# A change to a kernel

A Trainium2 kernel in raw Bass. Each change is traced through the code before it is run; then its result is given, and at the end why.

## The inputs

The reference program's inputs, by name, type and shape:

~~~text
dense_ctx: float32 [1024, 16]
ids: int32 [1024, 39]
tbl_0: float32 [12500, 16]
tbl_1: float32 [12500, 16]
tbl_2: float32 [125000, 16]
tbl_3: float32 [12500, 16]
tbl_4: float32 [1000, 16]
tbl_5: float32 [1250, 16]
tbl_6: float32 [1250, 16]
tbl_7: float32 [12500, 16]
tbl_8: float32 [1250, 16]
tbl_9: float32 [12500, 16]
tbl_10: float32 [125000, 16]
tbl_11: float32 [125000, 16]
tbl_12: float32 [12500, 16]
tbl_13: float32 [1000, 16]
tbl_14: float32 [125000, 16]
tbl_15: float32 [125000, 16]
tbl_16: float32 [125000, 16]
tbl_17: float32 [1000, 16]
tbl_18: float32 [125000, 16]
tbl_19: float32 [1250, 16]
tbl_20: float32 [1250, 16]
tbl_21: float32 [12500, 16]
tbl_22: float32 [1000, 16]
tbl_23: float32 [1000, 16]
tbl_24: float32 [1000, 16]
tbl_25: float32 [1000, 16]
tbl_26: float32 [12500, 16]
tbl_27: float32 [125000, 16]
tbl_28: float32 [1250, 16]
tbl_29: float32 [125000, 16]
tbl_30: float32 [1000, 16]
tbl_31: float32 [1250, 16]
tbl_32: float32 [1000, 16]
tbl_33: float32 [12500, 16]
tbl_34: float32 [12500, 16]
tbl_35: float32 [12500, 16]
tbl_36: float32 [1250, 16]
tbl_37: float32 [1250, 16]
tbl_38: float32 [125000, 16]
W_top1: float32 [400, 512]
b_top1: float32 [512]
W_top2: float32 [512, 256]
b_top2: float32 [256]
W_top3: float32 [256, 1]
L0_rec_f0: float32 [1521, 128]
L0_rec_f1: float32 [4992, 128]
L0_rec_f2: float32 [4992, 128]
~~~

## The kernel

This version passes the check below.

~~~python
import concourse.bass as bass
from concourse import mybir
from contextlib import ExitStack
FP32 = mybir.dt.float32
F32R = mybir.dt.float32r
I32 = mybir.dt.int32
ALU = mybir.AluOpType
ACT = mybir.ActivationFunctionType
AX = mybir.AxisListType
B, F, D, H = 1024, 39, 16, 128
N1, N2, ND = 512, 256, 16
P = 128
BLK_B = P // D
TILE_B = 4 * BLK_B
QUADS = B // P
TILES, BLOCKS = 4, 16
COLS = 4 * P
REP = 3
ONE = REP * F
ROW = ONE + 1
FX = F + 1
KPART = REP * F
SHIFTS = F // 2 + 1
PAIRK = (SHIFTS + REP - 1) // REP
LAST_ROWS = (SHIFTS - REP * (PAIRK - 1)) * F
XT_ROWS = 2 * F
PIECES = 10
A_PIECES = [0, 2, 4, 6, 8]
D_PIECES = [1, 3, 5, 7, 9]
D_OPS = sum(min(4, F - 4 * q) for q in D_PIECES)
PARTS = 4 * len(A_PIECES)
WARM_UP = 20
TREE = 3
BANKS = 5
S_T = [14, 20, 30, 30]
S_PAIR = [3 + 4 * k for k in range(PAIRK)]
S_HIGH = [x + 1 for x in S_PAIR]
S_LOW = [x + 2 for x in S_PAIR]
S_SUM = [x + 7 for x in S_PAIR]
S_G = [2, 12, 22, 32]
S_G_FIRST = [2, 12, 22, 38]
L3_STEP = 3
S_L3 = range(25, 25 + F // L3_STEP)
S_L3_COPY = 38
S_H1 = range(41, 41 + N1 // P)
S_RELU1 = range(45, 47)
S_H2 = range(50, 50 + N2 // P)
S_RELU2 = 52
S_Y = 55
G_LAG = 3
Q_HALVE, Q_FINISH = 7, 8
def rows_of(k):
    return KPART if k < PAIRK - 1 else LAST_ROWS
GATHER_BLOCKS = 14
EARLY = 7
AHEAD = 24
S_ROWS = [8, 10, 12]
def cin_kernel(nc, t, tables, out):
    ctx = ExitStack()
    with ctx:
        def sb(name, shape, dt=FP32):
            return ctx.enter_context(nc.sbuf_tensor(name, shape, dt))
        def bank(name):
            return ctx.enter_context(nc.psum_tensor(name, [P, 512], FP32))
        def sem(name):
            return ctx.enter_context(nc.semaphore(name))
        ident = sb("ident", [P, P])
        blockmask = sb("blockmask", [P, BLK_B])
        w0_hi = sb("w0_hi", [KPART, PAIRK, H], F32R)
        w0_lo = sb("w0_lo", [KPART, PAIRK, H], F32R)
        w1_hi = sb("w1_hi", [P, F * H], F32R)
        w1_lo = sb("w1_lo", [P, F * H], F32R)
        w2 = sb("w2", [P, F, H])
        wt1 = sb("wt1", [P, 3, N1])
        wt1_dense = sb("wt1_dense", [ND, N1])
        wt2 = sb("wt2", [P, N1 // P, N2])
        wt3 = sb("wt3", [P, N2 // P])
        bt1 = sb("bt1", [P, N1 // P])
        bt2 = sb("bt2", [P, N2 // P])
        dense = sb("dense", [ND, B])
        ids = sb("ids", [P, QUADS, F], I32)
        emb = sb("emb", [P, F, D])
        emb_rows = sb("emb_rows", [P, D, ROW])
        x_cols = [sb(f"x_cols{i}", [P, 4, ROW]) for i in range(TILES)]
        x_rep = [sb(f"x_rep{i}", [KPART, COLS]) for i in range(2)]
        partners = [sb(f"partners{i}", [KPART, PAIRK, COLS]) for i in range(2)]
        pairs = [sb(f"pairs{i}", [KPART, COLS]) for i in range(2)]
        pairs_hi = [sb(f"pairs_hi{i}", [KPART, COLS], F32R) for i in range(2)]
        pairs_lo = [sb(f"pairs_lo{i}", [KPART, COLS], F32R) for i in range(2)]
        cur1_hi = [sb(f"cur1_hi{i}", [P, COLS], F32R) for i in range(2)]
        cur1_lo = [sb(f"cur1_lo{i}", [P, COLS], F32R) for i in range(2)]
        parts = [sb(f"parts{i}", [P, PARTS, H]) for i in range(2)]
        tails = [sb(f"tails{i}", [P, 4, H]) for i in range(2)]
        cur2 = [sb(f"cur2_{i}", [P, H]) for i in range(2)]
        x_diag = [sb(f"x_diag{i}", [P, FX, BLK_B]) for i in range(2)]
        G = sb("G", [P, TILES, FX, TILE_B])
        sum1 = sb("sum1", [P, B])
        h1 = sb("h1", [P, N1 // P, P])
        h2 = sb("h2", [P, N2 // P, P])
        sum2, sum3 = h2[:, 0, :], h2[:, 1, :]
        y = sum1[0:1, :]
        pieces = [bank(f"pieces{i}") for i in range(BANKS)]
        xbank = bank("xbank")
        cur1_bank = bank("cur1_bank")
        gbank = bank("gbank")
        h_sums = [xbank[:, m * P:(m + 1) * P] for m in range(N1 // P)]
        h1_last = [pieces[m][:, 0:P] for m in range(N1 // P)]
        h2_last = [pieces[4][:, m * P:(m + 1) * P] for m in range(N2 // P)]
        w0_raw = partners[1][:, 0:2, :].rearrange("p j c -> p (j c)")[:, 0:PAIRK * H].rearrange(
            "p (k m) -> p k m", m=H)
        w0_swapped = partners[1][:, 2:4, :].rearrange("p j c -> p (j c)")[:, 0:PAIRK * H].rearrange(
            "p (k m) -> p k m", m=H)
        w1_raw = [(parts[i][:, 0:n, :], slice(i * PARTS * H, (i * PARTS + n) * H))
                  for i, n in ((0, PARTS), (1, F - PARTS))]
        shift_rows = G[0:F].rearrange("p t f b -> p (t f b)")[:, 0:PAIRK * KPART].rearrange(
            "p (k r) -> p k r", r=KPART)
        x_wide = t["x_wide"]
        const_loaded = sem("const_loaded")
        w0_loaded = sem("w0_loaded")
        w1_loaded = sem("w1_loaded")
        top_loaded = sem("top_loaded")
        ids_loaded = sem("ids_loaded")
        zeros_set = sem("zeros_set")
        w0_summed = sem("w0_summed")
        w0_hi_ready = sem("w0_hi_ready")
        w0_lo_ready = sem("w0_lo_ready")
        w1_hi_ready = sem("w1_hi_ready")
        w1_lo_ready = sem("w1_lo_ready")
        gathered = sem("gathered")
        rows_copied = sem("rows_copied")
        ones_set = sem("ones_set")
        x_loaded = [sem(f"x_loaded{i}") for i in range(TILES)]
        transposed = sem("transposed")
        x_rep_ready = sem("x_rep_ready")
        first_partners = sem("first_partners")
        wide_stored = sem("wide_stored")
        partners_loaded = [sem(f"partners_loaded{i}") for i in range(2)]
        pairs_ready = sem("pairs_ready")
        pairs_hi_ready = sem("pairs_hi_ready")
        pairs_lo_ready = sem("pairs_lo_ready")
        pairs_used = sem("pairs_used")
        cur1_hi_ready = sem("cur1_hi_ready")
        cur1_lo_ready = sem("cur1_lo_ready")
        sum1_ready = sem("sum1_ready")
        l2d_ready = sem("l2d_ready")
        l2a_ready = sem("l2a_ready")
        acc_done = sem("acc_done")
        prod_done = sem("prod_done")
        tree_done = sem("tree_done")
        halved = sem("halved")
        cur2_ready = sem("cur2_ready")
        x_diag_ready = sem("x_diag_ready")
        g_ready = sem("g_ready")
        g_copied = sem("g_copied")
        l3_ready = sem("l3_ready")
        l3_copied = sem("l3_copied")
        h1_ready = sem("h1_ready")
        h1_copied = sem("h1_copied")
        h2_ready = sem("h2_ready")
        h2_copied = sem("h2_copied")
        y_ready = sem("y_ready")
        y_copied = sem("y_copied")
        out_stored = sem("out_stored")
        block = ctx.enter_context(nc.Block())
        def wait(eng, s, value):
            if not isinstance(value, int) or value > 0:
                eng.wait_ge(s, value)
        def value(eng, v):
            if not isinstance(v, int):
                eng.compute_val(v)
            return v
        def over_quads(eng, quad):
            quad(0, True, False)
            with eng.Fori(1, QUADS - 1) as u:
                quad(u, False, False)
            quad(QUADS - 1, False, True)
        @block.sync
        def _(sp):
            sp.dma_start(ids[:], t["ids"].rearrange("(u p) f -> p u f", p=P)).then_inc(ids_loaded, 16)
            for part, cols in w1_raw:
                sp.dma_start(part, t["w1"][cols, :].rearrange("(f g) m -> g f m", g=H)).then_inc(w1_loaded, 16)
            sp.dma_start(ident[:], t["ident"]).then_inc(const_loaded, 16)
            sp.dma_start(blockmask[:], t["blockmask"]).then_inc(const_loaded, 16)
            sp.dma_start(shift_rows, t["shift_rows"]).then_inc(const_loaded, 16)
            whole = KPART * (PAIRK - 1)
            sp.dma_start(w0_raw[:, 0:PAIRK - 1, :],
                         t["w0"][0:whole, :].rearrange("(k p) m -> p k m", p=KPART)).then_inc(w0_loaded, 16)
            sp.dma_start(w0_raw[0:LAST_ROWS, PAIRK - 1, :], t["w0"][whole:, :]).then_inc(w0_loaded, 16)
            sp.dma_start(w0_swapped[F:KPART, 0, :], t["w0_swapped"][0:KPART - F, :]).then_inc(w0_loaded, 16)
            sp.dma_start(w0_swapped[:, 1:PAIRK - 1, :], t["w0_swapped"][KPART - F:whole - F, :].rearrange(
                "(k p) m -> p k m", p=KPART)).then_inc(w0_loaded, 16)
            sp.dma_start(w0_swapped[0:LAST_ROWS, PAIRK - 1, :], t["w0_swapped"][whole - F:, :]
                         ).then_inc(w0_loaded, 16)
            sp.dma_start(w2[:], t["w2"].rearrange("(f g) m -> g f m", g=H)).then_inc(top_loaded, 16)
            sp.dma_start(wt1[:], t["wt1"][0:3 * P, :].rearrange("(k p) n -> p k n", p=P)).then_inc(top_loaded, 16)
            sp.dma_start(wt1_dense[:], t["wt1"][3 * P:3 * P + ND, :]).then_inc(top_loaded, 16)
            sp.dma_start(wt2[:], t["wt2"].rearrange("(k p) n -> p k n", p=P)).then_inc(top_loaded, 16)
            sp.dma_start(wt3[:], t["wt3"]).then_inc(top_loaded, 16)
            sp.dma_start(bt1[:], t["bt1"]).then_inc(top_loaded, 16)
            sp.dma_start(bt2[:], t["bt2"]).then_inc(top_loaded, 16)
            sp.dma_start(dense[:], t["dense"]).then_inc(top_loaded, 16)
            def load_tile(u, i):
                copied = value(sp, u + 1)
                diag_used = value(sp, (u - 1) * BLOCKS + 4 * (i + 1))
                weighed = value(sp, ((u - 1) * BLOCKS + 4 * (i + 1)) * len(A_PIECES))
                wait(sp, x_diag_ready, diag_used)
                wait(sp, prod_done, weighed)
                wait(sp, rows_copied, copied)
                for j in range(4):
                    first = i * TILE_B + j * BLK_B
                    sp.dma_start(x_cols[i][:, j, :], emb_rows[first:first + BLK_B]).then_inc(x_loaded[i], 16)
            def spread_tile(tile, i):
                copied, stored = value(sp, tile + 1), value(sp, tile * 16)
                used = value(sp, (tile - 1) * PAIRK)
                sp.wait_ge(x_rep_ready, copied)
                sp.dma_start(x_wide[bass.ds(tile, 1), :, :].rearrange("o r c -> (o r) c"), x_rep[i % 2][0:XT_ROWS, :]
                             ).then_inc(wide_stored, 16)
                wait(sp, pairs_ready, used)
                sp.wait_ge(wide_stored, stored)
                for r in range(REP):
                    steps = len(range(r, SHIFTS, REP))
                    first = x_wide[bass.ds(tile, 1), r:r + F, :].rearrange("o r c -> (o r) c")
                    src = bass.AP(first.tensor, first.offset, [[COLS, F], [REP * COLS, steps], [1, COLS]])
                    sp.dma_start(partners[i % 2][r * F:(r + 1) * F, 0:steps, :], src
                                 ).then_inc(partners_loaded[i % 2], 16)
            load_tile(0, 0)
            load_tile(0, 1)
            sp.wait_ge(w0_lo_ready, 1)
            spread_tile(1, 1)
            def quad(u, first, last):
                load_tile(u, 2)
                spread_tile(u * TILES + 2, 2)
                load_tile(u, 3)
                spread_tile(u * TILES + 3, 3)
                if not last:
                    load_tile(u + 1, 0)
                    load_tile(u + 1, 1)
                    spread_tile((u + 1) * TILES, 0)
                    spread_tile((u + 1) * TILES + 1, 1)
            over_quads(sp, quad)
            sp.wait_ge(y_copied, QUADS)
            sp.dma_start(out, y).then_inc(out_stored, 16)
            sp.wait_ge(out_stored, 16)
        @block.gpsimd
        def _(pool):
            def gather(u, f):
                pool.indirect_dma_start(
                    emb[:, f, :], None, tables[f],
                    bass.IndirectOffsetOnAxis(ap=next_ids[:, f:f + 1], axis=0)).then_inc(gathered, 16)
            def add_parts(u, n):
                g, v, out4 = u * BLOCKS + n, parts[n % 2], tails[n % 2]
                pool.wait_ge(prod_done, (g + 1) * len(A_PIECES))
                pool.wait_ge(acc_done, (g + 1) * D_OPS)
                pool.tensor_tensor(v[:, 0:8], v[:, 0:8], v[:, 8:16], ALU.add).then_inc(tree_done, 1)
                pool.wait_ge(tree_done, g * TREE + 1)
                pool.tensor_tensor(v[:, 0:4], v[:, 0:4], v[:, 4:8], ALU.add).then_inc(tree_done, 1)
                wait(pool, cur2_ready, g - 1)
                pool.wait_ge(tree_done, g * TREE + 2)
                pool.tensor_tensor(out4[:], v[:, 0:4], v[:, 16:20], ALU.add).then_inc(tree_done, 1)
            def make_x_diag(u, n):
                g = u * BLOCKS + n
                wait(pool, g_ready, g - 1)
                x = x_cols[n // 4][:, n % 4, ONE - F:ONE + 1]
                pool.tensor_tensor(x_diag[n % 2][:], x.unsqueeze(2).to_broadcast([P, FX, BLK_B]),
                                   blockmask[:].unsqueeze(1).to_broadcast([P, FX, BLK_B]), ALU.mult
                                   ).then_inc(x_diag_ready, 1)
            next_ids = sb("next_ids", [P, F], I32)
            ids_moved = sem("ids_moved")
            def move_ids(u):
                pool.tensor_copy(next_ids[:], ids[:, u, :]).then_inc(ids_moved, 1)
                pool.wait_ge(ids_moved, u + 1)
            pool.memset(emb_rows[:, :, ONE:ONE + 1], 1.0).then_inc(ones_set, 1)
            pool.wait_ge(ids_loaded, 16)
            move_ids(0)
            for f in range(F):
                gather(0, f)
            pool.wait_ge(gathered, F * 16)
            pool.wait_ge(rows_copied, 1)
            move_ids(1)
            for f in range(AHEAD):
                gather(1, f)
            def quad(u, first, last):
                for n in range(0 if first else -EARLY, BLOCKS - EARLY):
                    k = n + EARLY
                    if first:
                        shares = range(min(F, AHEAD + 2 * n), min(F, AHEAD + 2 * n + 2))
                    elif k > 0 and not last:
                        shares = range(min(F, F * (k - 1) // GATHER_BLOCKS), min(F, F * k // GATHER_BLOCKS))
                    else:
                        shares = ()
                    for f in shares:
                        gather(u + 1, f)
                    add_parts(u, n)
                    if k == 0 and not last:
                        pool.wait_ge(gathered, (u + 1) * F * 16)
                        pool.wait_ge(rows_copied, u + 1)
                        move_ids(u + 1)
                    make_x_diag(u, n)
            pool.wait_ge(const_loaded, 3 * 16)
            over_quads(pool, quad)
            for n in range(BLOCKS - EARLY, BLOCKS - 1):
                add_parts(QUADS - 1, n)
                make_x_diag(QUADS - 1, n)
            make_x_diag(QUADS - 1, BLOCKS - 1)
        @block.scalar
        def _(act):
            def copy_rows(u, r):
                if r == 0:
                    act.wait_ge(gathered, (u + 1) * F * 16)
                    for i in range(TILES):
                        wait(act, x_loaded[i], u * 4 * 16)
                last = nc.scalar.activation(emb_rows[:, :, r * F:(r + 1) * F], emb[:].rearrange("p f d -> p d f"),
                                            ACT.Copy)
                if r == REP - 1:
                    last.then_inc(rows_copied, 1)
            def weigh_piece(u, n, q):
                g, i = u * BLOCKS + n, A_PIECES.index(q)
                k = g * len(A_PIECES) + i
                if i == 0:
                    wait(act, tree_done, (g - 1) * TREE)
                    act.wait_ge(x_loaded[n // 4], (u + 1) * 4 * 16)
                act.wait_ge(l2a_ready, k + 1)
                src = pieces[(n * PIECES + q) % BANKS]
                for r in range(4):
                    f = 4 * q + r
                    last = nc.scalar.activation(parts[n % 2][:, 4 * i + r, :], src[:, r * H:(r + 1) * H], ACT.Copy,
                                                scale=x_cols[n // 4][:, n % 4, f:f + 1])
                last.then_inc(prod_done, 1)
            def copy_x_rep(tile, i):
                act.wait_ge(transposed, tile + 1)
                wait(act, pairs_ready, (tile - 1) * PAIRK)
                wait(act, wide_stored, (tile - 2) * 16)
                nc.scalar.activation(x_rep[i % 2][:], xbank[0:KPART, :], ACT.Copy).then_inc(x_rep_ready, 1)
            def take_pairs_high(tile, i, k):
                g, buf, rows = tile * PAIRK + k, (i * PAIRK + k) % 2, rows_of(k)
                act.wait_ge(pairs_ready, g + 1)
                wait(act, pairs_used, g - 1)
                nc.scalar.activation(pairs_hi[buf][0:rows, :], pairs[buf][0:rows, :], ACT.Copy
                                     ).then_inc(pairs_hi_ready, 1)
            def copy_cur1_hi(tile, i):
                act.wait_ge(pairs_used, (tile + 1) * PAIRK)
                wait(act, l2d_ready, (tile - 1) * 4 * len(D_PIECES))
                nc.scalar.activation(cur1_hi[i % 2][:], cur1_bank[:], ACT.Copy).then_inc(cur1_hi_ready, 1)
            def copy_g(u, n):
                g = u * BLOCKS + n
                act.wait_ge(g_ready, g + 1)
                if n == 0:
                    wait(act, l3_copied, u)
                dst = G[:, n // 4, :, (n % 4) * BLK_B:(n % 4 + 1) * BLK_B]
                nc.scalar.activation(dst, gbank[:, 0:FX * BLK_B].rearrange("p (f b) -> p f b", b=BLK_B),
                                     ACT.Copy).then_inc(g_copied, 1)
            def copy_l3(u):
                act.wait_ge(l3_ready, u + 1)
                wait(act, y_ready, u)
                nc.scalar.activation(sum2.rearrange("p (t b) -> p t b", b=TILE_B), G[:, :, F, :], ACT.Copy)
                nc.scalar.activation(sum3, xbank[:, 0:P], ACT.Copy).then_inc(l3_copied, 1)
            def relu1(u, half, sums=h_sums):
                act.wait_ge(h1_ready, u + 1)
                wait(act, h2_ready, u)
                for m in range(half * N1 // P // 2, (half + 1) * N1 // P // 2):
                    last = nc.scalar.activation(h1[:, m, :], sums[m], ACT.Relu,
                                                bias=bt1[:, m:m + 1])
                last.then_inc(h1_copied, 1)
            def relu2(u, sums=h_sums):
                act.wait_ge(h2_ready, u + 1)
                act.wait_ge(h1_ready, u + 1)
                for m in range(N2 // P):
                    last = nc.scalar.activation(h2[:, m, :], sums[m], ACT.Relu,
                                                bias=bt2[:, m:m + 1])
                last.then_inc(h2_copied, 1)
            def copy_y(u):
                act.wait_ge(y_ready, u + 1)
                nc.scalar.activation(sum1[0:1, bass.ds(u * P, P)], xbank[0:1, 0:P], ACT.Copy).then_inc(y_copied, 1)
            act.wait_ge(w1_loaded, 2 * 16)
            for part, cols in w1_raw:
                last = nc.scalar.activation(w1_hi[:, cols], part.rearrange("p f m -> p (f m)"), ACT.Copy)
            last.then_inc(w1_hi_ready, 1)
            act.wait_ge(w0_summed, 1)
            nc.scalar.activation(w0_hi[:, 0:PAIRK - 1, :], w0_raw[:, 0:PAIRK - 1, :], ACT.Copy)
            nc.scalar.activation(w0_hi[0:LAST_ROWS, PAIRK - 1, :], w0_raw[0:LAST_ROWS, PAIRK - 1, :], ACT.Copy
                                 ).then_inc(w0_hi_ready, 1)
            act.wait_ge(ones_set, 1)
            for r in range(REP):
                copy_rows(0, r)
            copy_x_rep(0, 0)
            copy_x_rep(1, 1)
            for k in range(PAIRK):
                take_pairs_high(0, 0, k)
            copy_cur1_hi(0, 0)
            act.wait_ge(w1_lo_ready, 1)
            act.wait_ge(top_loaded, 8 * 16)
            def quad(u, first, last):
                for i in range(TILES):
                    tile, more = u * TILES + i, not (last and i == TILES - 1)
                    for s in range(4 * PIECES):
                        n, q = 4 * i + s // PIECES, s % PIECES
                        if q in A_PIECES:
                            weigh_piece(u, n, q)
                        if more and s in S_HIGH:
                            take_pairs_high(tile + 1, i + 1, S_HIGH.index(s))
                        if s == S_T[i] + 1 and not (last and i >= TILES - 2):
                            copy_x_rep(tile + 2, i + 2)
                        if s - 1 in (S_G_FIRST if i == 0 else S_G):
                            if n >= G_LAG:
                                copy_g(u, n - G_LAG)
                            elif not first:
                                copy_g(u - 1, BLOCKS + n - G_LAG)
                        at = 4 * PIECES * i + s
                        if not first:
                            if at == S_L3_COPY:
                                copy_l3(u - 1)
                            if at in S_RELU1:
                                relu1(u - 1, S_RELU1.index(at))
                            if at == S_RELU2:
                                relu2(u - 1)
                            if at - 1 == S_Y:
                                copy_y(u - 1)
                        if i == 2 and s in S_ROWS and not last:
                            copy_rows(u + 1, S_ROWS.index(s))
                        if more and s == S_SUM[-1] + 1:
                            copy_cur1_hi(tile + 1, i + 1)
            over_quads(act, quad)
            u = QUADS - 1
            for n in range(BLOCKS - G_LAG, BLOCKS):
                copy_g(u, n)
            copy_l3(u)
            relu1(u, 0, h1_last)
            relu1(u, 1, h1_last)
            relu2(u, h2_last)
            copy_y(u)
        @block.vector
        def _(dve):
            def sum_piece(u, n, q):
                g, i = u * BLOCKS + n, D_PIECES.index(q)
                if i == 0:
                    dve.wait_ge(prod_done, g * len(A_PIECES) + 1)
                dve.wait_ge(l2d_ready, g * len(D_PIECES) + i + 1)
                src = pieces[(n * PIECES + q) % BANKS]
                for r in range(min(4, F - 4 * q)):
                    f, e = 4 * q + r, 4 * i + r
                    acc = parts[n % 2][:, r, :]
                    if i > 0 and r % 2 == 0:
                        dve.wait_ge(acc_done, g * D_OPS + min(e - 2, D_OPS))
                    nc.vector.scalar_tensor_tensor(acc, src[:, r * H:(r + 1) * H], x_cols[n // 4][:, n % 4, f:f + 1],
                                                   acc, ALU.mult, ALU.add).then_inc(acc_done, 1)
            def make_pairs(tile, i, k):
                g, buf, rows = tile * PAIRK + k, (i * PAIRK + k) % 2, rows_of(k)
                if k == 0:
                    dve.wait_ge(x_rep_ready, tile + 1)
                    dve.wait_ge(partners_loaded[i % 2], (tile - i % 2) * 8 * REP + i % 2 * 16 * REP)
                wait(dve, pairs_lo_ready, g - 1)
                nc.vector.tensor_tensor(pairs[buf][0:rows, :], partners[i % 2][0:rows, k, :], x_rep[i % 2][0:rows, :],
                                        ALU.mult).then_inc(pairs_ready, 1)
            def make_first_pairs(k):
                rows = rows_of(k)
                dve.wait_ge(x_rep_ready, 1)
                dve.wait_ge(first_partners, k + 1)
                wait(dve, pairs_lo_ready, k - 1)
                nc.vector.tensor_tensor(pairs[k % 2][0:rows, :], pieces[k % BANKS][0:rows, :], x_rep[0][0:rows, :],
                                        ALU.mult).then_inc(pairs_ready, 1)
            def take_pairs_low(tile, i, k):
                g, buf, rows = tile * PAIRK + k, (i * PAIRK + k) % 2, rows_of(k)
                dve.wait_ge(pairs_hi_ready, g + 1)
                wait(dve, pairs_used, g - 1)
                nc.vector.tensor_tensor(pairs_lo[buf][0:rows, :], pairs[buf][0:rows, :],
                                        pairs_hi[buf][0:rows, :].bitcast(FP32), ALU.subtract
                                        ).then_inc(pairs_lo_ready, 1)
            def take_cur1(tile, col, i):
                dve.wait_ge(cur1_hi_ready, tile + 1)
                nc.vector.tensor_tensor(cur1_lo[i % 2][:], cur1_bank[:], cur1_hi[i % 2][:].bitcast(FP32),
                                        ALU.subtract).then_inc(cur1_lo_ready, 1)
                nc.vector.tensor_reduce(sum1[:, bass.ds(col, TILE_B)],
                                        cur1_bank[:].rearrange("p (b d) -> p b d", d=D), AX.X, ALU.add
                                        ).then_inc(sum1_ready, 1)
            def add_last_parts():
                g, v, out4 = QUADS * BLOCKS - 1, parts[(BLOCKS - 1) % 2], tails[(BLOCKS - 1) % 2]
                dve.wait_ge(prod_done, (g + 1) * len(A_PIECES))
                dve.wait_ge(acc_done, (g + 1) * D_OPS)
                nc.vector.tensor_tensor(v[:, 0:8], v[:, 0:8], v[:, 8:16], ALU.add).then_inc(tree_done, 1)
                dve.wait_ge(tree_done, g * TREE + 1)
                nc.vector.tensor_tensor(v[:, 0:4], v[:, 0:4], v[:, 4:8], ALU.add).then_inc(tree_done, 1)
                dve.wait_ge(cur2_ready, g - 1)
                dve.wait_ge(tree_done, g * TREE + 2)
                nc.vector.tensor_tensor(out4[:], v[:, 0:4], v[:, 16:20], ALU.add).then_inc(tree_done, 1)
            def halve_tails(u, n):
                g, v = u * BLOCKS + n, tails[n % 2]
                dve.wait_ge(tree_done, (g + 1) * TREE)
                nc.vector.tensor_tensor(v[:, 0:2], v[:, 0:2], v[:, 2:4], ALU.add).then_inc(halved, 1)
            def finish_cur2(u, n):
                g, v = u * BLOCKS + n, tails[n % 2]
                wait(dve, g_ready, g - 1)
                dve.wait_ge(halved, g + 1)
                nc.vector.tensor_tensor(cur2[n % 2][:], v[:, 0], v[:, 1], ALU.add).then_inc(cur2_ready, 1)
            nc.vector.memset(w0_swapped[0:F, 0, :], 0.0).then_inc(zeros_set, 1)
            dve.wait_ge(w0_loaded, 5 * 16)
            dve.wait_ge(zeros_set, 1)
            for rows, ks in ((KPART, slice(0, PAIRK - 1)), (LAST_ROWS, slice(PAIRK - 1, PAIRK))):
                last = nc.vector.tensor_tensor(w0_raw[0:rows, ks, :], w0_raw[0:rows, ks, :], w0_swapped[0:rows, ks, :],
                                               ALU.add)
            last.then_inc(w0_summed, 1)
            dve.wait_ge(w0_hi_ready, 1)
            for rows, ks in ((KPART, slice(0, PAIRK - 1)), (LAST_ROWS, slice(PAIRK - 1, PAIRK))):
                last = nc.vector.tensor_tensor(w0_lo[0:rows, ks, :], w0_raw[0:rows, ks, :],
                                               w0_hi[0:rows, ks, :].bitcast(FP32), ALU.subtract)
            last.then_inc(w0_lo_ready, 1)
            dve.wait_ge(w1_hi_ready, 1)
            for part, cols in w1_raw:
                last = nc.vector.tensor_tensor(w1_lo[:, cols], part.rearrange("p f m -> p (f m)"),
                                               w1_hi[:, cols].bitcast(FP32), ALU.subtract)
            last.then_inc(w1_lo_ready, 1)
            make_first_pairs(0)
            for k in range(1, PAIRK):
                make_first_pairs(k)
                take_pairs_low(0, 0, k - 1)
            take_pairs_low(0, 0, PAIRK - 1)
            take_cur1(0, 0, 0)
            def quad(u, first, last):
                for i in range(TILES):
                    tile, more = u * TILES + i, not (last and i == TILES - 1)
                    for s in range(4 * PIECES):
                        n, q = 4 * i + s // PIECES, s % PIECES
                        if q in D_PIECES:
                            sum_piece(u, n, q)
                        if q in (Q_HALVE, Q_FINISH):
                            step = halve_tails if q == Q_HALVE else finish_cur2
                            if n >= 2:
                                step(u, n - 2)
                            elif not first:
                                step(u - 1, BLOCKS + n - 2)
                        if more and s in S_PAIR:
                            make_pairs(tile + 1, i + 1, S_PAIR.index(s))
                        if more and s in S_LOW:
                            take_pairs_low(tile + 1, i + 1, S_LOW.index(s))
                        if more and s == S_SUM[-1] + 2:
                            take_cur1(tile + 1, (tile + 1) * TILE_B, i + 1)
            over_quads(dve, quad)
            halve_tails(QUADS - 1, BLOCKS - 2)
            finish_cur2(QUADS - 1, BLOCKS - 2)
            add_last_parts()
            halve_tails(QUADS - 1, BLOCKS - 1)
            finish_cur2(QUADS - 1, BLOCKS - 1)
        @block.tensor
        def _(pe):
            def transpose_x(tile, u, i, first=True):
                pe.wait_ge(x_loaded[i], (u + 1) * 4 * 16)
                wait(pe, x_rep_ready, tile)
                if i == 3 and not first:
                    pe.wait_ge(y_copied, u)
                for j in range(4):
                    last = nc.tensor.transpose(xbank[0:KPART, j * P:(j + 1) * P], x_cols[i][:, j, 0:KPART], ident[:])
                last.then_inc(transposed, 1)
            def shift_first(k):
                if k == 0:
                    pe.wait_ge(x_rep_ready, 1)
                wait(pe, pairs_ready, k - BANKS + 1)
                nc.tensor.matmul(pieces[k % BANKS][0:rows_of(k), :], shift_rows[:, k, 0:rows_of(k)], x_rep[0][0:F, :],
                                 start=True, stop=True).then_inc(first_partners, 1)
            def sum_pairs(tile, i, k):
                g, buf, rows = tile * PAIRK + k, (i * PAIRK + k) % 2, rows_of(k)
                pe.wait_ge(pairs_lo_ready, g + 1)
                if k == 0:
                    wait(pe, cur1_lo_ready, tile)
                    wait(pe, sum1_ready, tile)
                hi, lo = pairs_hi[buf][0:rows, :], pairs_lo[buf][0:rows, :]
                nc.tensor.matmul(cur1_bank[:], w0_hi[0:rows, k, :], hi, start=k == 0, stop=False)
                nc.tensor.matmul(cur1_bank[:], w0_lo[0:rows, k, :], hi, start=False, stop=False)
                nc.tensor.matmul(cur1_bank[:], w0_hi[0:rows, k, :], lo, start=False, stop=k == PAIRK - 1
                                 ).then_inc(pairs_used, 1)
            def layer2_piece(u, n, q):
                width = min(4, F - 4 * q) * H
                dst = pieces[(n * PIECES + q) % BANKS]
                g, back = (u * BLOCKS + n, q - BANKS) if q >= BANKS else (u * BLOCKS + n - 1, q - BANKS + PIECES)
                if back in D_PIECES:
                    wait(pe, acc_done, g * D_OPS + min(4 * (D_PIECES.index(back) + 1), D_OPS))
                else:
                    wait(pe, prod_done, g * len(A_PIECES) + A_PIECES.index(back) + 1)
                lo, hi = cur1_lo[n // 4 % 2], cur1_hi[n // 4 % 2]
                cols = slice(n % 4 * P, (n % 4 + 1) * P)
                ws = slice(4 * q * H, 4 * q * H + width)
                nc.tensor.matmul(dst[:, 0:width], hi[:, cols], w1_hi[:, ws], start=True, stop=False)
                nc.tensor.matmul(dst[:, 0:width], hi[:, cols], w1_lo[:, ws], start=False, stop=False)
                nc.tensor.matmul(dst[:, 0:width], lo[:, cols], w1_hi[:, ws], start=False, stop=True
                                 ).then_inc(l2d_ready if q in D_PIECES else l2a_ready, 1)
            def make_g(u, n):
                g = u * BLOCKS + n
                pe.wait_ge(cur2_ready, g + 1)
                pe.wait_ge(x_diag_ready, g + 1)
                wait(pe, g_copied, g)
                nc.tensor.matmul(gbank[:, 0:FX * BLK_B], cur2[n % 2][:], x_diag[n % 2][:].rearrange("p f b -> p (f b)"),
                                 start=True, stop=True).then_inc(g_ready, 1)
            def layer3(u, step, tiles):
                if step == 0:
                    pe.wait_ge(g_copied, (u + 1) * BLOCKS)
                    pe.wait_ge(x_rep_ready, tiles)
                for f in range(step * L3_STEP, (step + 1) * L3_STEP):
                    last = nc.tensor.matmul(xbank[:, 0:P], w2[:, f, :], G[:, :, f, :], start=f == 0, stop=f == F - 1)
                if step == F // L3_STEP - 1:
                    last.then_inc(l3_ready, 1)
            def top1_early(u, m, sums):
                dst, ms = sums[m], slice(m * P, (m + 1) * P)
                if m == 0:
                    pe.wait_ge(sum1_ready, (u + 1) * TILES)
                nc.tensor.matmul(dst, wt1[:, 0, ms], sum1[:, bass.ds(u * P, P)], start=True, stop=False)
                nc.tensor.matmul(dst, wt1_dense[:, ms], dense[:, bass.ds(u * P, P)], start=False, stop=False)
            def top1_late(u, m, sums):
                dst, ms = sums[m], slice(m * P, (m + 1) * P)
                nc.tensor.matmul(dst, wt1[:, 1, ms], sum2, start=False, stop=False)
                last = nc.tensor.matmul(dst, wt1[:, 2, ms], sum3, start=False, stop=True)
                if m == N1 // P - 1:
                    last.then_inc(h1_ready, 1)
            def top2(u, m, sums=h_sums):
                pe.wait_ge(h1_copied, (u + 1) * 2)
                for k in range(N1 // P):
                    last = nc.tensor.matmul(sums[m], wt2[:, k, m * P:(m + 1) * P], h1[:, k, :],
                                            start=k == 0, stop=k == N1 // P - 1)
                if m == N2 // P - 1:
                    last.then_inc(h2_ready, 1)
            def top3(u):
                pe.wait_ge(h2_copied, u + 1)
                for k in range(N2 // P):
                    last = nc.tensor.matmul(xbank[0:1, 0:P], wt3[:, k:k + 1], h2[:, k, :], start=k == 0,
                                            stop=k == N2 // P - 1)
                last.then_inc(y_ready, 1)
            def warm_up(count, bank):
                for _ in range(count):
                    nc.tensor.matmul(bank[:], w1_hi[:, 0:P], w1_hi[:, 0:512], start=True, stop=True)
            pe.wait_ge(w1_hi_ready, 1)
            pe.wait_ge(gathered, F * 16)
            warm_up(WARM_UP, pieces[0])
            pe.wait_ge(const_loaded, 3 * 16)
            transpose_x(0, 0, 0)
            warm_up(4, pieces[0])
            pe.wait_ge(w0_hi_ready, 1)
            pe.wait_ge(w0_lo_ready, 1)
            ahead = BANKS
            for k in range(ahead):
                shift_first(k)
                if k == 1:
                    transpose_x(1, 0, 1)
            for k in range(PAIRK):
                sum_pairs(0, 0, k)
                if k + ahead < PAIRK:
                    shift_first(k + ahead)
            pe.wait_ge(w1_hi_ready, 1)
            pe.wait_ge(w1_lo_ready, 1)
            pe.wait_ge(top_loaded, 8 * 16)
            def quad(u, first, last):
                for i in range(TILES):
                    tile, more = u * TILES + i, not (last and i == TILES - 1)
                    nu, ni = (u, i + 2) if i < TILES - 2 else (u + 1, i + 2 - TILES)
                    pe.wait_ge(cur1_hi_ready, tile + 1)
                    pe.wait_ge(cur1_lo_ready, tile + 1)
                    for s in range(4 * PIECES):
                        n, q = 4 * i + s // PIECES, s % PIECES
                        layer2_piece(u, n, q)
                        if s == S_T[i] and not (last and i >= TILES - 2):
                            transpose_x(tile + 2, nu, ni, first)
                        if more and s in S_SUM:
                            sum_pairs(tile + 1, i + 1, S_SUM.index(s))
                        if s in (S_G_FIRST if i == 0 else S_G):
                            if n >= G_LAG:
                                make_g(u, n - G_LAG)
                            elif not first:
                                make_g(u - 1, BLOCKS + n - G_LAG)
                        at = 4 * PIECES * i + s
                        if not first:
                            if at in S_L3:
                                layer3(u - 1, S_L3.index(at), u * TILES + 3)
                            if at in S_H1:
                                if at == S_H1[0]:
                                    pe.wait_ge(l3_copied, u)
                                top1_early(u - 1, S_H1.index(at), h_sums)
                                top1_late(u - 1, S_H1.index(at), h_sums)
                            if at in S_H2:
                                top2(u - 1, S_H2.index(at))
                            if at == S_Y:
                                top3(u - 1)
            over_quads(pe, quad)
            u = QUADS - 1
            pe.wait_ge(cur1_lo_ready, QUADS * TILES)
            pe.wait_ge(sum1_ready, QUADS * TILES)
            warm_up(4, cur1_bank)
            make_g(u, BLOCKS - 3)
            warm_up(4, cur1_bank)
            make_g(u, BLOCKS - 2)
            pe.wait_ge(acc_done, QUADS * BLOCKS * D_OPS)
            pe.wait_ge(prod_done, QUADS * BLOCKS * len(A_PIECES))
            for m in range(N1 // P):
                top1_early(u, m, h1_last)
            warm_up(5, cur1_bank)
            make_g(u, BLOCKS - 1)
            for step in range(F // L3_STEP):
                layer3(u, step, QUADS * TILES)
            pe.wait_ge(l3_copied, u + 1)
            for m in range(N1 // P):
                top1_late(u, m, h1_last)
            for m in range(N2 // P):
                top2(u, m, h2_last)
            top3(u)
def kernel(**inputs):
    import numpy as np
    import concourse.bacc as bacc
    from concourse.bass_utils import run_bass_kernel_spmd
    i = np.arange(F)
    w0 = np.asarray(inputs["L0_rec_f0"])
    rows = np.concatenate([i * F + (i + s) % F for s in range(SHIFTS)])
    swapped = np.concatenate([(i + s) % F * F + i for s in range(1, SHIFTS)])
    blockmask = np.repeat(np.eye(BLK_B, dtype=np.float32), D, axis=0)
    k, row = np.arange(PAIRK)[:, None], np.arange(KPART)[None, :]
    source = (row % F + REP * k + row // F) % F
    shift_rows = (np.arange(F)[:, None, None] == source).astype(np.float32)
    def by_partition(v):
        return np.ascontiguousarray(np.asarray(v).reshape(-1, P).T)
    arrays = {
        "ids": np.asarray(inputs["ids"]),
        "w0": w0[rows], "w0_swapped": w0[swapped],
        "w1": np.asarray(inputs["L0_rec_f1"]), "w2": np.asarray(inputs["L0_rec_f2"]),
        "wt1": np.asarray(inputs["W_top1"]), "bt1": by_partition(inputs["b_top1"]),
        "wt2": np.asarray(inputs["W_top2"]), "bt2": by_partition(inputs["b_top2"]),
        "wt3": by_partition(inputs["W_top3"]),
        "dense": np.ascontiguousarray(np.asarray(inputs["dense_ctx"]).T),
        "ident": np.eye(P, dtype=np.float32), "blockmask": blockmask,
        "shift_rows": shift_rows,
    }
    for f in range(F):
        arrays[f"tbl_{f}"] = np.asarray(inputs[f"tbl_{f}"])
    nc = bacc.Bacc("TRN2", target_bir_lowering=False, num_devices=1)
    t = {k: nc.dram_tensor(f"in_{k}", v.shape, mybir.dt.from_np(v.dtype), kind="ExternalInput").ap()
         for k, v in arrays.items()}
    t["x_wide"] = nc.dram_tensor("x_wide", (B // TILE_B, XT_ROWS, COLS), FP32, kind="Internal").ap()
    out = nc.dram_tensor("out", (1, B), FP32, kind="ExternalOutput").ap()
    cin_kernel(nc, t, [t[f"tbl_{f}"] for f in range(F)], out)
    r = run_bass_kernel_spmd(nc, [{f"in_{k}": v for k, v in arrays.items()}], core_ids=[0])
    return r.results[0]["out"].reshape(B, 1)
~~~

## The check

Each version is built for the chip and then run in the instruction-level simulator with its race detector on. The run must end, and the outputs must be finite and agree with the reference within bounds. A version can fail by a data race, a semaphore race, a deadlock, NaN or inf, wrong values, a read of memory that it has not written, or a refusal by the build. The simulator fills memory that was never written with NaN and refuses most reads of bytes that still belong to an earlier tile.

## Change 1, to the kernel above

~~~diff
--- before.py
+++ after.py
@@ -29,7 +29,7 @@
 D_PIECES = [1, 3, 5, 7, 9]
 D_OPS = sum(min(4, F - 4 * q) for q in D_PIECES)
 PARTS = 4 * len(A_PIECES)
-WARM_UP = 20
+WARM_UP = 14
 TREE = 3
 BANKS = 5
 S_T = [14, 20, 30, 30]
@@ -52,6 +52,7 @@
 def rows_of(k):
     return KPART if k < PAIRK - 1 else LAST_ROWS
 GATHER_BLOCKS = 14
+FIRST_F = 34
 EARLY = 7
 AHEAD = 24
 S_ROWS = [8, 10, 12]
@@ -380,8 +381,12 @@
             nc.scalar.activation(w0_hi[0:LAST_ROWS, PAIRK - 1, :], w0_raw[0:LAST_ROWS, PAIRK - 1, :], ACT.Copy
                                  ).then_inc(w0_hi_ready, 1)
             act.wait_ge(ones_set, 1)
-            for r in range(REP):
-                copy_rows(0, r)
+            for fs, count in ((slice(0, FIRST_F), FIRST_F), (slice(FIRST_F, F), F)):
+                act.wait_ge(gathered, count * 16)
+                for r in range(REP):
+                    last = nc.scalar.activation(emb_rows[:, :, r * F + fs.start:r * F + fs.stop],
+                                                emb[:, fs].rearrange("p f d -> p d f"), ACT.Copy)
+            last.then_inc(rows_copied, 1)
             copy_x_rep(0, 0)
             copy_x_rep(1, 1)
             for k in range(PAIRK):
~~~

### Trace

1. The diff, hunk by hunk.
- Hunk 1: `WARM_UP` goes from 20 to 14. It touches the count of PE matmuls into `pieces[0]`.
- Hunk 2: new constant `FIRST_F = 34`.
- Hunk 3: on ACT, `copy_rows(0, r)` for r = 0..2 is replaced by two groups of three copies, with slices 0:34 and 34:39. It touches `emb`, `emb_rows`, `gathered` and `rows_copied`.

2. Hunk 1. `warm_up` issues `start=True, stop=True` matmuls into `pieces[0]` with no increment, so no semaphore count depends on the number. The first of them stays behind `pe.wait_ge(w1_hi_ready, 1)` and `pe.wait_ge(gathered, F * 16)`. `shift_first(0)` later rewrites the bank with `start=True`. Six fewer matmuls change timing only.

3. Waits removed with the old block. `copy_rows(0, 0)` held `act.wait_ge(gathered, 624)`, since (0+1)·39·16 = 624. It also held `wait(act, x_loaded[i], 0)`, which the helper drops because the value is 0. The new block has `gathered >= 34·16 = 544` and then `gathered >= 39·16 = 624`. The only new threshold is 544.

4. Shapes and coverage. Group 1 writes `emb_rows` columns 0:34, 39:73 and 78:112, shape [128, 16, 34]. It reads `emb[:, 0:34]` rearranged to [128, 16, 34]. Group 2 writes 34:39, 73:78 and 112:117, shape [128, 16, 5], from `emb[:, 34:39]`. Together they cover columns 0..116. Column `ONE` = 117 comes from the Pool memset, behind `act.wait_ge(ones_set, 1)`. Both operands are fp32 in SBUF with partitions on dim 0, which ACT may read and write. No column is left unwritten, and none is written twice.

5. `rows_copied`. `last.then_inc(rows_copied, 1)` sits outside both loops, on the sixth copy, so it fires once as before. Waiters `wait(sp, rows_copied, 1)` in `load_tile(0, i)` and `pool.wait_ge(rows_copied, 1)` see the same value 1. The Trainium skill, page "PSUM — Partial Sum Buffer", states that ScalarE's queue is strict FIFO and that an increment attached to an instruction fires on its completion. The six copies write disjoint columns and none reads another's output. The counts for later quads still come from the untouched `copy_rows(u + 1, ...)`.

6. Who increments `gathered` before these waits. Pool runs `for f in range(F): gather(0, f)`, which is 39 indirect DMAs. Each ends in `.then_inc(gathered, 16)` and writes `emb[:, f, :]`. No wait stands between them, so up to 39 are in flight on one semaphore. The next gathers, `gather(1, f)`, sit behind `pool.wait_ge(gathered, F * 16)` and `pool.wait_ge(rows_copied, 1)`. Until then the semaphore can reach at most 624.

7. The second wait, 624. It equals the total of all 39 DMAs, so only the completion of every one meets it. Group 2's read of `emb[:, 34:39]` is ordered behind its writers. The other waits on `gathered` in the kernel (Pool, PE, `copy_rows`) all use full totals (u+1)·624 of this kind.

8. The first wait, 544. Does it prove that gathers f = 0..33 have landed? The Trainium skill, page "DMA: Bandwidth & Descriptors", states that each of the 16 DMA engines posts its own +1, that nothing orders DMAs across the engines, and that with several DMAs in flight on one semaphore a later DMA's early increments can fill the count before an earlier one has landed. By hand: 15 engines finish all 39 shares, 15·39 = 585, which passes 544 with the sixteenth engine having posted nothing. A milder case: gathers 0..32 complete (528), and gathers 33 and 34 post 8 each (544). Half of `emb[:, 33, :]` is then outstanding. At whole-DMA grain, any 34 of the 39 completions give 544, for instance f = 0..32 and f = 34. No line makes Pool wait for 544 before issuing `gather(0, 34)`. The wait can be met by different sets of increments.

9. What follows that wait. The three copies of group 1 read `emb[:, 0:34]`, and only this wait orders them against the gathers. ACT's earlier waits are `w1_loaded`, `w0_summed` and `ones_set`; the memset behind `ones_set` precedes the gathers on Pool and says nothing of them. The read can therefore overlap a gather's write, or meet bytes never written. Both are consequences of the ambiguous wait and come after it in ACT's program order.

10. Deadlock. 544 and 624 are both reached once the gathers end, and the gathers need only `ids_loaded` and `ids_moved`. ACT is never stuck here. Write-after-read on `emb` stays closed by `pool.wait_ge(rows_copied, 1)` before `gather(1, f)`.

11. Weighing. Hunks 1 and 2 are harmless, and coverage and counts hold. The fault is `act.wait_ge(gathered, 544)`: a partial total on a semaphore with 39 unordered DMAs. The ambiguity is present on every schedule and is met before the reads. The data race on `emb` is second. The forecast is a semaphore race on `gathered`.

Verdict before the run: it fails with a semaphore race (chance of passing: 10 in 100).

### Result

The version failed with a semaphore race.

~~~text
SemaphoreRace: Activation (I-1401) waits for semaphore $111 gathered >= 544, which can be met by Pool (I-350) (incremented it to 16), Pool (I-353) (incremented it to 32), Pool (I-356) (incremented it to 48), Pool (I-359) (incremented it to 64), Pool (I-362) (incremented it to 80), Pool (I-365) (incremented it to 96), Pool (I-368) (incremented it to 112), Pool (I-371) (incremented it to 128), Pool (I-374) (incremented it to 144), Pool (I-377) (incremented it to 160), Pool (I-380) (incremented it to 176), Pool (I-383) (incremented it to 192), Pool (I-386) (incremented it to 208), Pool (I-389) (incremented it to 224), Pool (I-392) (incremented it to 240), Pool (I-395) (incremented it to 256), Pool (I-398) (incremented it to 272), Pool (I-401) (incremented it to 288), Pool (I-404) (incremented it to 304), Pool (I-407) (incremented it to 320), Pool (I-410) (incremented it to 336), Pool (I-413
~~~

## Trying a fix

Step 8 found this: 544 on `gathered` can be filled by different sets of the 39 gathers, and the list, cut at "I-413", names Pool's increments. A repair must hold gathers 34 to 38 behind the first 34; a Pool wait does so without altering any total.

~~~diff
--- before.py
+++ after.py
@@ -275,4 +275,6 @@
             move_ids(0)
             for f in range(F):
+                if f == FIRST_F:
+                    pool.wait_ge(gathered, FIRST_F * 16)
                 gather(0, f)
             pool.wait_ge(gathered, F * 16)
~~~

When Pool waits for 544, only gathers 0 to 33 have been issued, so all of them are needed. Gathers 34 to 38 then come after every increment that ACT's wait counts, and the reads of `emb[:, 0:34]` follow their writers. The total stays 624. Pool's new wait needs only its own earlier gathers, so no deadlock arises. A second fault in the split copies that the first one hid remains possible but unlikely. Chance of passing: 93 in 100.

The patched version passed the check.

The run confirms that the split copies and `WARM_UP = 14` pass together with the new Pool wait; the patched version was not run on a chip. The patch cures the fault with more order than needed: the last five gathers no longer overlap the first 34. "A repair must hold gathers 34 to 38" is too strong: a separate semaphore for the first 34, with the totals on `gathered` adjusted, would also order the reads.

## Why change 1 failed

The deciding rule comes from the Trainium skill, page "DMA: Bandwidth & Descriptors": each of the 16 engines posts its own +1, so increments of later DMAs can fill a partial count. Before the change, `copy_rows` waited for the full total, and `pool.wait_ge(rows_copied, 1)` held back the next gathers. A chip is exposed too: the same page reports stale partitions on trn2 from this pattern (not run for this kernel).

The trace in hindsight. The forecast was right, and by the real cause. Step 8 decided it, with the bound from steps 3, 6 and 7; its sums recount: 15·39 = 585, 33·16 = 528, 528 + 8 + 8 = 544. The result agrees with the ranking in step 11: the wait is what was reported. The unordered read of `emb[:, 0:34]` in step 9 was not reported. The patched version keeps that early read and passes, so ordering the increments closed both. It also keeps `WARM_UP = 14` and all six copies, which supports steps 2, 4 and 5 in the simulator.

To carry over. When a change lowers a wait on a DMA semaphore to start a consumer early, count the DMAs that can be in flight on that semaphore at the wait. A value below their full total does not show which ones have landed, unless the later DMAs are issued only after that value has been reached.
